# A change to a kernel

A Trainium2 kernel in Tile. Each change is traced through the code before it is run; then its result is given, and at the end why.

## The inputs

From the reference program:

~~~python
kernel_name = 'mk_conv_attn_hybrid_d4_conv_nchw128_0f295e'
~~~

The reference program's inputs, by name, type and shape:

~~~text
x: float32 [16, 128, 28, 28]
L0_conv_W: float32 [128, 128, 3, 3]
L1_conv_w1: float32 [128, 128, 3, 3]
L1_conv_w2: float32 [128, 128, 3, 3]
L1_conv_gamma1: float32 [128]
L1_conv_beta1: float32 [128]
L1_conv_mean1: float32 [128]
L1_conv_var1: float32 [128]
L1_conv_gamma2: float32 [128]
L1_conv_beta2: float32 [128]
L1_conv_mean2: float32 [128]
L1_conv_var2: float32 [128]
L2_attn_W: float32 [128, 128]
L2_attn_v: float32 [128]
L2_ffn_router_w: float32 [128, 8]
L2_ffn_router_b: float32 [8]
L2_ffn_expert_w: float32 [8, 128, 128]
L2_ffn_expert_b: float32 [8, 128]
L3_attn_W: float32 [384, 128]
L3_attn_b: float32 [384]
L3_ffn_sigma: float32 [16]
L3_ffn_phi: float32 [4096, 16]
L3_ffn_M_u: float32 [4, 3, 128, 128]
L3_ffn_M_phi_plus: float32 [4, 16, 128, 128]
L3_ffn_M_phi_minus: float32 [4, 16, 128, 128]
L3_ffn_log_weights: float32 [4]
L3_ffn_gumbel: float32 [4]
~~~

## The kernel

This version passes the check below. Parts that the changes do not touch are left out, as marked.

~~~python
from contextlib import ExitStack
import concourse.bass as bass
import concourse.tile as tile
from concourse import bass_isa, mybir
from concourse._compat import with_exitstack
from concourse.masks import make_identity
F32 = mybir.dt.float32
U8 = mybir.dt.uint8
AF = mybir.ActivationFunctionType
ALU = mybir.AluOpType
AX = mybir.AxisListType
PSUM = bass.MemoryType.PSUM
B, C, HW = 16, 128, 28
T = HW * HW
P = 128
PR, PC = 2 * HW + 4, HW + 2
OR = 2 * HW + 2
ROWS = [0, 14, 29, 43]
NCK = 14 * HW
TAPS = [(dy, dx) for dy in range(3) for dx in range(3)]
ACT_TAPS = [0, 2, 6, 8]
MAX_TAPS = [(1,), (3, 4), (5, 7)]
KINDS = [("a", 0), ("m", (1,)), ("a", 2), ("m", (3, 4)), ("a", 6), ("m", (5, 7)), ("a", 8)]
# ... lines 24 to 31 stand in the diff
NS = 4
NAR = 3
class Steps:
    def __init__(self, *gens):
        self.gens = [g for g in gens if g is not None]
    def step(self, n=1):
        while n and self.gens:
            try:
                next(self.gens[0])
                n -= 1
            except StopIteration:
                self.gens.pop(0)
    def drain(self):
        while self.gens:
            self.step()
def bc(ap, axis, n):
    ap = ap.unsqueeze(axis)
    return ap.to_broadcast([n if i == axis else s for i, s in enumerate(ap.shape)])
def rows_of(ap, n):
    return ap.unsqueeze(0).to_broadcast([n, ap.shape[0]])
@with_exitstack
def kernel_body(ctx: ExitStack, tc: tile.TileContext, a: dict, out: bass.AP):
    nc = tc.nc
    keep = ctx.enter_context(tc.tile_pool(name="keep", bufs=1))
    ident = keep.tile([P, P], F32, name="ident")
    make_identity(nc, ident)
    ones = keep.tile([P, P], F32, name="ones")
    nc.vector.memset(ones, 1.0)
    mhalf = keep.tile([P, NK], F32, name="mhalf")
    nc.vector.memset(mhalf, -0.5)
    levels = keep.tile([P, B, T], U8, name="levels")
    conv_layers(tc, a, levels, ident, ones, mhalf)
    token_layers(tc, a, out, levels, ident, ones, mhalf)
def rsqrt(nc, out, x, eps, mhalf):
    nc.vector.tensor_scalar(out, x, eps, None, ALU.add)
    nc.gpsimd.tensor_tensor(out, out, mhalf, ALU.pow)
@with_exitstack
def conv_layers(ctx, tc, a, levels, ident, ones, mhalf):
    nc = tc.nc
    const = ctx.enter_context(tc.tile_pool(name="a_const", bufs=1))
    xpool = ctx.enter_context(tc.tile_pool(name="a_x", bufs=2))
    small = ctx.enter_context(tc.tile_pool(name="a_small", bufs=2))
    abspool = ctx.enter_context(tc.tile_pool(name="a_abs", bufs=8))
    maxpool = ctx.enter_context(tc.tile_pool(name="a_max", bufs=8))
    ypool = ctx.enter_context(tc.tile_pool(name="a_y", bufs=3))
    psacc = ctx.enter_context(tc.tile_pool(name="a_acc", bufs=1, space=PSUM))
    psm = ctx.enter_context(tc.tile_pool(name="a_psm", bufs=4, space=PSUM))
    NP = B // 2
    def load_x(p):
        x = xpool.tile([P, 2, T], F32, tag="x", name=f"x{p}")
# ... lines 82 to 84 left out
    w0 = const.tile([P, 9, P], F32, name="w0")
    nc.scalar.dma_start(w0, a["L0_conv_W"])
    wq = {}
    for name in ("L1_conv_w1", "L1_conv_w2"):
        wq[name] = const.tile([P, 9, P], F32, name=name)
        nc.scalar.dma_start(wq[name], a[name])
    bnp = const.tile([P, 8], F32, name="bnp")
    for i, name in enumerate(("gamma1", "beta1", "mean1", "var1", "gamma2", "beta2", "mean2", "var2")):
        nc.sync.dma_start(bnp[:, i : i + 1], a["L1_conv_" + name].unsqueeze(1))
    sel = {}
    for name, factor in (("a", -1.0), ("m", -2.0)):
        sel[name] = const.tile([P, 63], F32, name="sel_" + name)
        nc.vector.memset(sel[name], 0.0)
        nc.vector.memset(sel[name][:, 31:32], factor)
    grp = const.tile([P, P], F32, name="grp")
    nc.gpsimd.memset(grp, 0.25)
    g3 = grp.rearrange("p (g c) -> p g c", c=4)
    nc.gpsimd.affine_select(out=g3, in_=g3, pattern=[[-4, 32], [0, 4]], base=0, channel_multiplier=1,
                            compare_op=ALU.is_ge, fill=0.0)
    nc.gpsimd.affine_select(out=g3, in_=g3, pattern=[[4, 32], [0, 4]], base=3, channel_multiplier=-1,
                            compare_op=ALU.is_ge, fill=0.0)
    pads = [const.tile([P, PR, PC], F32, name=f"pad{i}") for i in range(2)]
    x1p = const.tile([P, PR, PC], F32, name="x1p")
    q1p = const.tile([P, PR, PC], F32, name="q1p")
    for t in (*pads, x1p, q1p):
        nc.vector.memset(t, 0.0)
    nw0 = const.tile([P, 9, P], F32, name="nw0")
    nc.scalar.mul(nw0, w0, -1.0)
    wsum = const.tile([P, P], F32, name="wsum")
    flat = [k for ks in MAX_TAPS for k in ks]
    nc.vector.tensor_tensor(wsum, w0[:, flat[0], :], w0[:, flat[1], :], ALU.add)
    for k in flat[2:]:
        nc.vector.tensor_tensor(wsum, wsum, w0[:, k, :], ALU.add)
    sw_ps = psm.tile([P, 512], F32, tag="psm", name="sw_ps")
    nc.tensor.matmul(sw_ps[:, :1], wsum, ones[:, :1], start=True, stop=True)
    sw = const.tile([P, 1], F32, name="sw")
    nc.vector.tensor_copy(sw, sw_ps[:, :1])
    def quantized_weights():
        for name, w in wq.items():
            nc.scalar.activation(w, w, AF.Tanh)
            mx = small.tile([P, 1], F32, tag="mx", name="mx_" + name)
            nc.vector.tensor_reduce(mx, w.rearrange("p k f -> p (k f)"), AX.X, ALU.max, apply_absolute_value=True)
# ... lines 127 to 137 left out
    def norms():
        for i, unit in ((0, NLEV), (1, NLEV * NLEV)):
# ... lines 140 to 143 left out
            bias = const.tile([P, 1], F32, name=f"bias{i}")
# ... lines 145 to 151 left out
    def group_norm(p):
        x, pad = xs[p], pads[p % 2]
        stats = small.tile([P, 2, 2, 6], F32, tag="stats", name=f"stats{p}")
        mv = small.tile([P, 2, 2], F32, tag="mv", name=f"mv{p}")
        for im in range(2):
            for h in range(2):
                nc.vector.bn_stats(stats[:, im, h, :], x[:, im, h * NCK : (h + 1) * NCK])
            nc.vector.bn_aggr(mv[:, im, :], stats[:, im])
        yield
        ps = psm.tile([P, 512], F32, tag="psm", name=f"gm_ps{p}")
        nc.tensor.matmul(ps[:, :2], grp, mv[:, :, 0], start=True, stop=True)
        gm = small.tile([P, 2], F32, tag="gm", name=f"gm{p}")
        nc.vector.tensor_copy(gm, ps[:, :2])
        dev = small.tile([P, 2], F32, tag="dev", name=f"dev{p}")
        nc.vector.tensor_tensor(dev, mv[:, :, 0], gm, ALU.subtract)
        nc.vector.tensor_tensor(dev, dev, dev, ALU.mult)
        nc.vector.tensor_tensor(dev, dev, mv[:, :, 1], ALU.add)
        yield
        ps = psm.tile([P, 512], F32, tag="psm", name=f"gv_ps{p}")
        nc.tensor.matmul(ps[:, :2], grp, dev, start=True, stop=True)
        rstd = small.tile([P, 2], F32, tag="rstd", name=f"rstd{p}")
        rsqrt(nc, rstd, ps[:, :2], 1e-5, mhalf[:, :2])
        yield
        for im in range(2):
            nc.vector.tensor_scalar(
                inner(pad, im), x[:, im, :].rearrange("p (h w) -> p h w", w=HW),
                gm[:, im : im + 1], rstd[:, im : im + 1], ALU.subtract, ALU.mult,
            )
            yield
    def window(t, tap, row, n):
        dy, dx = TAPS[tap]
        return t[:, row + dy : row + dy + n, dx : dx + HW]
    def l1_distances(p, background):
        pad = pads[p % 2]
        accs = [psacc.tile([P, 512], F32, tag=f"acc{c}", name=f"acc{p}_{c}") for c in range(4)]
        for i, k in enumerate(flat):
            for c in range(4):
                nc.tensor.matmul(accs[c][:, :NCK], ones, window(pad, k, ROWS[c], 14), start=i == 0, stop=False)
        for m in range(32):
            for kind, taps in KINDS:
                made = []
                for j in range(4):
                    f = 32 * j + m
                    if kind == "a":
                        d = abspool.tile([P, OR, HW], F32, tag="abs", name=f"abs{p}_{f}_{taps}")
                        nc.scalar.activation(d, window(pad, taps, 0, OR), AF.Abs, bias=nw0[:, taps, f : f + 1])
                    else:
                        d = maxpool.tile([P, OR, HW], F32, tag="max", name=f"max{p}_{f}_{taps[0]}")
                        nc.vector.tensor_scalar(d, window(pad, taps[0], 0, OR), w0[:, taps[0], f : f + 1], None, ALU.max)
                        for k in taps[1:]:
                            nc.vector.scalar_tensor_tensor(
                                d, window(pad, k, 0, OR), w0[:, k, f : f + 1], d, ALU.max, ALU.add)
                    made.append(d)
# ... lines 205 to 213 left out
                background.step()
        background.drain()
        for c in range(4):
            im, r = divmod(ROWS[c], 29)
            nc.vector.scalar_tensor_tensor(
                inner(x1p, im)[:, r : r + 14, :], accs[c][:, :NCK].rearrange("p (h w) -> p h w", w=HW), sw,
                xs[p][:, im, r * HW : r * HW + NCK].rearrange("p (h w) -> p h w", w=HW), ALU.add, ALU.add,
            )
    def conv(src, w, c):
        ps = psm.tile([P, 512], F32, tag="psm", name="conv_ps")
        for i, k in enumerate(CONV_TAPS):
            nc.tensor.matmul(ps[:, :NCK], w[:, k, :], window(src, k, ROWS[c], 14),
                             start=i == 0, stop=i == len(CONV_TAPS) - 1)
        return ps
    def quantized_convs(p):
        for c in range(4):
            im, r = divmod(ROWS[c], 29)
            ps = conv(x1p, wq["L1_conv_w1"], c)
            y = ypool.tile([P, 14, HW], F32, tag="y", name=f"y1_{p}_{c}")
            yf = y.rearrange("p h w -> p (h w)")
            nc.scalar.activation(yf, ps[:, :NCK], AF.Relu, bias=bn[0][1], scale=bn[0][0])
            nc.vector.tensor_scalar(yf, yf, 1.0, NLEV, ALU.min, ALU.mult)
            nc.vector.tensor_scalar(inner(q1p, im)[:, r : r + 14, :], y, MAGIC, MAGIC, ALU.add, ALU.subtract)
            yield
        for c in range(4):
            im, r = divmod(ROWS[c], 29)
            ps = conv(q1p, wq["L1_conv_w2"], c)
            y = ypool.tile([P, 14, HW], F32, tag="y", name=f"y2_{p}_{c}")
            yf = y.rearrange("p h w -> p (h w)")
            nc.scalar.activation(yf, ps[:, :NCK], AF.Identity, bias=bn[1][1], scale=bn[1][0])
            nc.vector.tensor_tensor(y, y, inner(x1p, im)[:, r : r + 14, :], ALU.add)
            nc.vector.tensor_scalar(yf, yf, 0.0, 1.0, ALU.max, ALU.min)
            nc.vector.tensor_scalar(yf, yf, NLEV, MAGIC, ALU.mult, ALU.add)
            nc.vector.tensor_scalar(levels[:, 2 * p + im, r * HW : r * HW + NCK], yf, MAGIC, None, ALU.subtract)
            yield
    Steps(group_norm(0)).drain()
    for p in range(NP):
        if p + 1 < NP:
            xs[p + 1] = load_x(p + 1)
        l1_distances(p, Steps(
            *((quantized_weights(), norms()) if p == 0 else (quantized_convs(p - 1),)),
# ... lines 255 to 260 stand in the diff
    const = ctx.enter_context(tc.tile_pool(name="b_const", bufs=1))
# ... lines 262 to 268 stand in the diff
        return psm.tile([P, 512], F32, tag="psm", name=name)
    def load(name, shape, src, eng=None):
        t = const.tile(shape, F32, name=name)
        (eng or nc.sync).dma_start(t, src)
        return t
    wa = load("wa", [P, P], a["L2_attn_W"])
    vz = const.tile([P, 63], F32, name="vz")
# ... lines 276 to 282 stand in the diff
    for i in range(NT):
        nc.sync.dma_start(eb[NE * i : NE * i + NE, i, :], a["L2_ffn_expert_b"])
    wqkv = load("wqkv", [P, 3 * P], a["L3_attn_W"])
    bqk = const.tile([P, 2], F32, name="bqk")
    for i in range(2):
# ... lines 288 to 316 stand in the diff
    m_ar = const.tile([P, NAR, P], F32, name="m_ar")
    mask = const.tile([P, TH], F32, name="mask")
    def spectral_weights():
        lw = two.tile([P, NS], F32, tag="lw", name="lw")
        nc.sync.dma_start(lw, rows_of(a["L3_ffn_log_weights"], P))
        gu = two.tile([P, NS], F32, tag="gu", name="gu")
        nc.sync.dma_start(gu, rows_of(a["L3_ffn_gumbel"], P))
        sg = const.tile([P, NK], F32, name="sg")
        nc.sync.dma_start(sg, rows_of(a["L3_ffn_sigma"], P))
        quarter = const.tile([P, NK], F32, name="quarter")
        nc.vector.memset(quarter, 0.25)
        nc.gpsimd.tensor_tensor(sg, sg, quarter, ALU.pow)
        nc.vector.tensor_tensor(lw, lw, gu, ALU.add)
        s1 = two.tile([P, 1], F32, tag="s1", name="s1")
        nc.vector.tensor_reduce(s1, lw, AX.X, ALU.max)
        nc.vector.tensor_scalar(lw, lw, s1, None, ALU.subtract)
        nc.scalar.activation(lw, lw, AF.Exp)
        nc.vector.tensor_reduce(s1, lw, AX.X, ALU.add)
        nc.vector.reciprocal(s1, s1)
        soft = const.tile([P, NS], F32, name="soft")
        nc.vector.tensor_scalar(soft, lw, s1, None, ALU.mult)
        yield
        hard = const.tile([P, NS], F32, name="hard")
        nc.vector.tensor_reduce(s1, soft, AX.X, ALU.max)
        nc.vector.tensor_scalar(hard, soft, s1, None, ALU.is_equal)
        nc.vector.tensor_tensor(hard, hard, falling[:, :NS], ALU.mult)
        nc.vector.tensor_reduce(s1, hard, AX.X, ALU.max)
        nc.vector.tensor_scalar(hard, hard, s1, None, ALU.is_equal)
        w = const.tile([P, NS], F32, name="mix")
        nc.vector.tensor_tensor(w, hard, soft, ALU.subtract)
        nc.vector.tensor_tensor(w, w, soft, ALU.add)
        nc.vector.tensor_scalar(mask, ones[:, :1].to_broadcast([P, TH]), hard[:, 0:1], None, ALU.mult)
        for i in range(1, NS):
            nc.vector.tensor_scalar(mask[:, : TH >> i], mask[:, : TH >> i], hard[:, i : i + 1], None, ALU.add)
        yield
        def mixed(dst, src):
            nc.vector.tensor_scalar(dst, src[:, 0], w[:, 0:1], None, ALU.mult)
# ... lines 354 to 367 stand in the diff
                got.append(t)
            me, mo = m_even[:, k : k + 2, :], m_odd[:, k : k + 2, :]
            mixed(me, got[0])
            mixed(mo, got[1])
            yield
            s = bc(sg[:, k : k + 2], 2, P)
            dif = got[0][:, 0]
            nc.vector.tensor_tensor(dif, me, mo, ALU.subtract)
            nc.vector.tensor_tensor(me, me, mo, ALU.add)
# ... lines 377 to 492 stand in the diff
            n = min(3, NT - i0)
# ... lines 494 to 505 stand in the diff
                                               ALU.mult, ALU.add)
# ... lines 507 to 542 stand in the diff
                nc.vector.scalar_tensor_tensor(cur, pick, -2.0, cur, ALU.mult, ALU.add)
            picks.append(pick)
            yield
        nc.vector.tensor_tensor(den, den, r1, ALU.add)
# ... lines 547 to 656 stand in the diff
                s = 2 + par - j
                nc.tensor.matmul(acc[par][:, :TH], m_ar[:, j, :], ut[:, s : s + 2 * TH - 1 : 2],
                                 start=j == 0, stop=False)
            yield
        jobs = [(k, odd, par) for k in range(NK) for odd in range(2) for par in range(2)]
        def mix(job, u):
            k, odd, par = job
            to = par ^ odd
# ... lines 665 to 688 stand in the diff
            nc.vector.tensor_tensor(s, s, tt[:, par : par + 2 * TH - 1 : 2], ALU.add)
        nc.sync.dma_start(out[b], y)
        yield
    Steps(head(0)).drain()
    for b in range(B):
        prev = b - 1
        scores(
            b,
            Steps(attend(prev) if b else None),
            Steps(
                *((experts(prev), linear_attention(prev), spectral(prev)) if b else (spectral_weights(), bands())),
                head(b + 1) if b + 1 < B else None,
# ... lines 701 to 703 left out
def _laid_out(inputs):
    import numpy as np
    got = {k: np.asarray(v) for k, v in inputs.items()}
    got["x"] = got["x"].reshape(B, C, T)
    for name in ("L0_conv_W", "L1_conv_w1", "L1_conv_w2"):
        got[name] = got[name].transpose(1, 2, 3, 0).reshape(P, 9, P)
    got["L2_attn_W"] = got["L2_attn_W"].T
    got["L3_attn_W"] = got["L3_attn_W"].T
    phi = got["L3_ffn_phi"][:T].reshape(TH, 2, NK).transpose(1, 2, 0).reshape(2 * NK, TH)
    got["L3_ffn_phi"] = np.concatenate([np.zeros((2 * NK, HB - 1), phi.dtype), phi], axis=1)
    return {k: np.ascontiguousarray(v) for k, v in got.items()}
def kernel(**inputs):
    import concourse.bacc as _bacc
    from concourse.bass_utils import run_bass_kernel_spmd as _run
# ... lines 718 to 724 left out
    out = nc.dram_tensor("out_0_dram", (B, C, T), F32, kind="ExternalOutput").ap()
# ... lines 726 to 729 left out
~~~

## The check

Each version is built for the chip and then run in the instruction-level simulator with its race detector on. The run must end, and the outputs must be finite and agree with the reference within bounds. A version can fail by a data race, a semaphore race, a deadlock, NaN or inf, wrong values, a read of memory that it has not written, or a refusal by the build. The simulator fills memory that was never written with NaN and refuses most reads of bytes that still belong to an earlier tile. Tile gives a tile its slot at its first write; tiles of one tag take their slots in the order in which the code first writes them, while other ready work may be reordered; a deadlock over slots is found when the kernel is built.

## Change 1, to the kernel above

~~~diff
--- before.py
+++ after.py
@@ -24,8 +24,11 @@
 CONV_TAPS = [1, 2, 3, 4, 5, 6, 7]
 MAGIC = 12582912.0
 NLEV = 15.0
-TB, NT = 112, 7
-HB, NH = 98, 4
+TB, NT, Q = 112, 7, 28
+TW = NT * P
+HB = 98
+WIN = T // 2 + 2
+SPAN = T // 2 + TB
 TH = T // 2
 NE = 8
 NK = 16
@@ -255,6 +258,12 @@
             group_norm(p + 1) if p + 1 < NP else None,
         ))
     Steps(quantized_convs(NP - 1)).drain()
+def blk(ap, i):
+    return ap[:, i * P : (i + 1) * P]
+def cols(ap, lo, n):
+    return ap[:, lo // Q * 32 : (lo + n) // Q * 32].rearrange("p (n c) -> p n c", c=32)[:, :, :Q]
+def in_rows(ap):
+    return ap.rearrange("p (n c) -> p n c", c=Q)
 @with_exitstack
 def token_layers(ctx, tc, a, out, levels, ident, ones, mhalf):
     nc = tc.nc
@@ -262,7 +271,8 @@
     one = ctx.enter_context(tc.tile_pool(name="b_one", bufs=1))
     two = ctx.enter_context(tc.tile_pool(name="b_two", bufs=2))
     three = ctx.enter_context(tc.tile_pool(name="b_three", bufs=3))
-    pss = ctx.enter_context(tc.tile_pool(name="b_pss", bufs=1, space=PSUM))
+    ring = ctx.enter_context(tc.tile_pool(name="b_ring", bufs=4))
+    pss = ctx.enter_context(tc.tile_pool(name="b_pss", bufs=2, space=PSUM))
     psacc = ctx.enter_context(tc.tile_pool(name="b_psacc", bufs=2, space=PSUM))
     psm = ctx.enter_context(tc.tile_pool(name="b_psm", bufs=4, space=PSUM))
     def ps(name):
@@ -276,7 +286,7 @@
     nc.vector.memset(vz, 0.0)
     nc.sync.dma_start(vz[:, 31:32], a["L2_attn_v"].unsqueeze(1))
     rw = load("rw", [P, NE], a["L2_ffn_router_w"])
-    rb = load("rb", [TB, NE], rows_of(a["L2_ffn_router_b"], TB))
+    rb = load("rb", [P, NE], rows_of(a["L2_ffn_router_b"], P))
     ew = load("ew", [P, NE, P], a["L2_ffn_expert_w"].rearrange("e d c -> d e c"))
     eb = const.tile([P, NT, P], F32, name="eb")
     nc.vector.memset(eb, 0.0)
@@ -288,29 +298,54 @@
         nc.sync.dma_start(bqk[:, i : i + 1], a["L3_attn_b"][i * P : (i + 1) * P].unsqueeze(1))
     bqk1 = const.tile([P, 2], F32, name="bqk1")
     nc.vector.tensor_scalar(bqk1, bqk, 1.0, None, ALU.add)
-    bv = load("bv", [TB, P], rows_of(a["L3_attn_b"][2 * P : 3 * P], TB))
-    causal = const.tile([TB, TB], F32, name="causal")
+    bv = load("bv", [P, P], rows_of(a["L3_attn_b"][2 * P : 3 * P], P))
+    causal = const.tile([P, P], F32, name="causal")
     nc.gpsimd.memset(causal, 1.0)
-    nc.gpsimd.affine_select(out=causal, in_=causal, pattern=[[1, TB]], base=0, channel_multiplier=-1,
+    nc.gpsimd.affine_select(out=causal, in_=causal, pattern=[[1, P]], base=0, channel_multiplier=-1,
                             compare_op=ALU.is_ge, fill=0.0)
     falling = const.tile([P, NE], F32, name="falling")
     for e in range(NE):
         nc.vector.memset(falling[:, e : e + 1], float(NE - e))
-    band = const.tile([HB, 2 * NK, TH], F32, name="band")
-    flip = const.tile([HB, HB], F32, name="flip")
+    picks_tokens = const.tile([P, TB], F32, name="picks_tokens")
+    nc.vector.tensor_copy(picks_tokens.rearrange("p (q c) -> p q c", c=Q),
+                          ident.rearrange("p (q c) -> p q c", c=32)[:, :, :Q])
+    held = const.tile([P, 1], F32, name="held")
+    nc.vector.tensor_reduce(held, picks_tokens, AX.X, ALU.add)
+    nowhere = const.tile([P, 1], F32, name="nowhere")
+    nc.vector.tensor_scalar(nowhere, held, 1.0, 1e30, ALU.subtract, ALU.mult)
+    nc.vector.tensor_scalar(bv, bv, held, None, ALU.mult)
+    near = const.tile([P, SPAN], F32, name="near")
+    far = ring.tile([P, SPAN], F32, tag="th", name="far")
+    nc.gpsimd.memset(near, 0.0)
+    nc.gpsimd.memset(far, 0.0)
+    for q in range(4):
+        rows = slice(32 * q, 32 * q + 32)
+        for t, sign, base, op, fill in (
+            (near, 1, 0, ALU.not_equal, 0.5), (near, -1, 1, ALU.is_gt, 1.0),
+            (far, 1, -T // 2, ALU.not_equal, 0.5), (far, 1, -T // 2, ALU.is_ge, 1.0),
+        ):
+            nc.gpsimd.affine_select(out=t[rows], in_=t[rows], pattern=[[sign, SPAN]], base=base - sign * Q * q,
+                                    channel_multiplier=-sign, compare_op=op, fill=fill)
+    nc.vector.tensor_tensor(near, near, far, ALU.mult)
+    nc.vector.tensor_scalar(near, near, held, None, ALU.mult)
+    band = const.tile([P, 2 * NK, TH], F32, name="band")
+    flip = const.tile([P, P], F32, name="flip")
     nc.gpsimd.memset(flip, 0.0)
-    nc.gpsimd.affine_select(out=flip, in_=flip, pattern=[[1, HB]], base=1 - HB, channel_multiplier=1,
+    nc.gpsimd.affine_select(out=flip, in_=flip, pattern=[[1, P]], base=1 - P, channel_multiplier=1,
                             compare_op=ALU.not_equal, fill=1.0)
     def bands():
         phi = a["L3_ffn_phi"]
         row = phi.shape[1]
+        low = P - HB
         for r in range(0, 2 * NK, 2):
-            t = two.tile([HB, 2, TH], F32, tag="mload", name=f"band_in{r}")
-            nc.sync.dma_start(t, bass.AP(phi.tensor, r * row, [[1, HB], [row, 2], [1, TH]]))
+            t = ring.tile([P, 2, TH], F32, tag="th", name=f"band_in{r}")
+            nc.gpsimd.memset(t[:low, :, :low], 0.0)
+            nc.sync.dma_start(t[:low, :, low:], bass.AP(phi.tensor, r * row, [[1, low], [row, 2], [1, TH - low]]))
+            nc.sync.dma_start(t[low:], bass.AP(phi.tensor, r * row, [[1, HB], [row, 2], [1, TH]]))
             for k in range(2):
                 q = ps(f"band{r}")
-                nc.tensor.matmul(q[:HB, :TH], flip, t[:, k, :], start=True, stop=True)
-                nc.scalar.copy(band[:, r + k, :], q[:HB, :TH])
+                nc.tensor.matmul(q[:, :TH], flip, t[:, k, :], start=True, stop=True)
+                nc.scalar.copy(band[:, r + k, :], q[:, :TH])
             yield
     m_even = const.tile([P, NK, P], F32, name="m_even")
     m_odd = const.tile([P, NK, P], F32, name="m_odd")
@@ -354,14 +389,14 @@
             for i in range(1, NS):
                 nc.vector.scalar_tensor_tensor(dst, src[:, i], w[:, i : i + 1], dst, ALU.mult, ALU.add)
         for j in range(NAR):
-            t = two.tile([P, NS, 2, P], F32, tag="mload", name=f"m_ar{j}")
+            t = ring.tile([P, NS, 2, P], F32, tag="th", name=f"m_ar{j}")
             nc.sync.dma_start(t[:, :, 0, :], a["L3_ffn_M_u"][:, j].rearrange("s d e -> d s e"))
             mixed(m_ar[:, j, :], t[:, :, 0, :])
         yield
         for k in range(0, NK, 2):
             got = []
             for name in ("plus", "minus"):
-                t = two.tile([P, NS, 2, P], F32, tag="mload", name=f"m_{name}{k}")
+                t = ring.tile([P, NS, 2, P], F32, tag="th", name=f"m_{name}{k}")
                 for i in range(NS):
                     nc.sync.dma_start(
                         t[:, i], a["L3_ffn_M_phi_" + name][i, k : k + 2].rearrange("k d e -> d k e"))
@@ -377,116 +412,146 @@
             nc.vector.tensor_tensor(me, me, s, ALU.mult)
             nc.vector.tensor_tensor(mo, dif, s, ALU.mult)
             yield
+    n1s = [const.tile([P, NT, P + 1], F32, name=f"n1_{i}") for i in range(2)]
+    for t in n1s:
+        nc.vector.memset(t[:, :, P : P + 1], 1.0)
+    vx = const.tile([P, NT, P + 1], F32, name="vx")
+    nc.vector.tensor_copy(vx[:, :, P : P + 1], bc(held, 1, NT))
+    ut = const.tile([P, 2 + 8 * P], F32, name="ut")
+    nc.gpsimd.memset(ut, 0.0)
+    sc = const.tile([P, NT, TW], F32, name="sc")
+    nc.gpsimd.memset(sc, 0.0)
+    xt, qt, kt = (const.tile([P, TW], F32, name=name) for name in ("xt", "qt", "kt"))
+    for t in (xt, qt, kt):
+        nc.gpsimd.memset(t, 0.0)
     def layer_norm(dst, t, eps, name):
-        stats = two.tile([TB, NT, 6], F32, tag="ln_stats", name="st_" + name)
-        mv = two.tile([TB, NT, 2], F32, tag="ln_mv", name="mv_" + name)
+        stats = two.tile([P, NT, 6], F32, tag="ln_stats", name="st_" + name)
+        mv = two.tile([P, NT, 2], F32, tag="ln_mv", name="mv_" + name)
         for i in range(NT):
             nc.vector.bn_stats(stats[:, i, :], t[:, i, :])
             nc.vector.bn_aggr(mv[:, i, :], stats[:, i, :])
-        yield
-        rstd = two.tile([TB, NT], F32, tag="ln_rstd", name="rs_" + name)
-        rsqrt(nc, rstd, mv[:, :, 1], eps, mhalf[:TB, :NT])
+        rstd = two.tile([P, NT], F32, tag="ln_rstd", name="rs_" + name)
+        rsqrt(nc, rstd, mv[:, :, 1], eps, mhalf[:, :NT])
+        yield
         yield
         for i in range(NT):
             nc.vector.tensor_scalar(dst[:, i, :], t[:, i, :], mv[:, i, 0:1], rstd[:, i : i + 1],
                                     ALU.subtract, ALU.mult)
         yield
+    def later(jobs, lag):
+        for s in range(len(jobs) + lag):
+            if s < len(jobs):
+                jobs[s][0]()
+            if s >= lag:
+                jobs[s - lag][1]()
+            yield
     def to_channels(dst, t, name):
+        jobs = []
         for i0 in range(0, NT, 4):
             n = min(4, NT - i0)
-            q = ps("tc_" + name)
-            for i in range(n):
-                nc.tensor.transpose(q[:, i * TB : (i + 1) * TB], t[:, i0 + i, :P], ident[:TB, :TB])
-            nc.scalar.copy(dst[:, i0 * TB : (i0 + n) * TB], q[:, : n * TB])
-            yield
+            def first(i0=i0, n=n, got={}):
+                q = got[i0] = ps("tc_" + name)
+                for i in range(n):
+                    nc.tensor.transpose(blk(q, i), t[:, i0 + i, :P], ident)
+            def second(i0=i0, n=n, got=first.__defaults__[2]):
+                nc.scalar.copy(dst(i0 * TB, n * TB), cols(got[i0], 0, n * TB))
+            jobs.append((first, second))
+        yield from later(jobs, 2)
     def to_tokens(dst, t, name):
+        jobs = []
         for i0 in range(0, NT, 4):
             n = min(4, NT - i0)
-            q = ps("tt_" + name)
-            for i in range(n):
-                nc.tensor.transpose(q[:TB, i * P : (i + 1) * P], t[:, (i0 + i) * TB : (i0 + i + 1) * TB], ident)
-            nc.scalar.copy(dst[:, i0 : i0 + n, :P], q[:TB, : n * P].rearrange("p (n c) -> p n c", c=P))
-            yield
+            def first(i0=i0, n=n, got={}):
+                q = got[i0] = ps("tt_" + name)
+                for i in range(n):
+                    nc.tensor.transpose(q[:, i * P : (i + 1) * P], blk(t, i0 + i), ident)
+            def second(i0=i0, n=n, got=first.__defaults__[2]):
+                nc.scalar.copy(dst[:, i0 : i0 + n, :P], got[i0][:, : n * P].rearrange("p (n c) -> p n c", c=P))
+            jobs.append((first, second))
+        yield from later(jobs, 2)
     state = {}
     def head(b):
-        xc = one.tile([P, T], F32, tag="xc", name=f"xc{b}")
-        nc.vector.tensor_scalar(xc, levels[:, b, :], 1.0 / NLEV, None, ALU.mult)
-        t = two.tile([TB, NT, P], F32, tag="t", name=f"t{b}")
-        yield from to_tokens(t, xc, f"x{b}")
-        n1 = two.tile([TB, NT, P + 1], F32, tag="n1", name=f"n1_{b}")
-        nc.vector.memset(n1[:, :, P : P + 1], 1.0)
+        nc.vector.tensor_scalar(cols(xt, 0, T), in_rows(levels[:, b, :]), 1.0 / NLEV, None, ALU.mult)
+        t = two.tile([P, NT, P], F32, tag="t", name=f"t{b}")
+        yield from to_tokens(t, xt, f"x{b}")
+        n1 = n1s[b % 2]
         yield from layer_norm(n1[:, :, :P], t, 1e-5, f"a{b}")
-        n1t = one.tile([P, T], F32, tag="xc", name=f"n1t{b}")
-        yield from to_channels(n1t, n1, f"n1{b}")
-        wi = two.tile([P, T], F32, tag="wi", name=f"wi{b}")
+        n1t = one.tile([P, T], F32, tag="tt", name=f"n1t{b}")
+        yield from to_channels(lambda lo, n: in_rows(n1t[:, lo : lo + n]), n1, f"n1{b}")
+        wi = two.tile([P, T + SPAN], F32, tag="wi", name=f"wi{b}")
         for h in range(2):
             q = ps(f"wi{b}")
             nc.tensor.matmul(q[:, :TH], wa, n1t[:, h * TH : (h + 1) * TH], start=True, stop=True)
+            yield
+            yield
             nc.scalar.copy(wi[:, h * TH : (h + 1) * TH], q[:, :TH])
-            yield
+        nc.vector.tensor_copy(wi[:, T:], wi[:, :SPAN])
         state[b] = t, n1, wi
     def scores(b, first, rest):
         wi = state[b][2]
-        units = sum(28 * (2 if NT - ib > 4 else 1) for ib in range(NT))
-        done = 0
-        sc = None
         for ib in range(NT):
-            n = (NT - ib) * TB
-            nch = 2 if n > 512 else 1
-            w = n // nch
-            sp = pss.tile([P, 2, 512], F32, tag="sp", name=f"sp{b}_{ib}")
-            for m in range(32):
-                js = [j for j in range(4) if 32 * j + m < TB]
-                for c in range(nch):
-                    lo = ib * TB + c * w
-                    th = three.tile([P, 4, 448], F32, tag="th", name=f"th{b}_{ib}_{m}_{c}", bufs=4)
-                    for k, j in enumerate(js):
-                        i = ib * TB + 32 * j + m
-                        nc.vector.tensor_scalar(th[:, k, :w], wi[:, lo : lo + w], wi[:, i : i + 1], None, ALU.add)
-                    nc.scalar.activation(th[:, : len(js), :w], th[:, : len(js), :w], AF.Tanh)
-                    for k, j in enumerate(js):
-                        nc.tensor.matmul(
-                            sp[32 * j : 32 * j + 32, c, :w], vz[:, 31 - m : 63 - m], th[:, k, :w],
-                            start=m == 0, stop=m == (15 if j == 3 else 31),
-                        )
-                    done += 1
-                    if first.gens:
-                        first.step()
-                    elif done % 2:
-                        rest.step()
+            sp = pss.tile([P, 512], F32, tag="sp", name=f"sp{b}_{ib}")
+            units = [(0, (0, 1), SPAN + 2), (0, (2, 3), SPAN + 2)] + [(m, (0, 1, 2, 3), WIN) for m in range(1, Q)]
+            for n, (m, js, w) in enumerate(units):
+                th = ring.tile([P, 4, WIN], F32, tag="th", name=f"th{b}_{ib}_{n}")
+                if m == 0:
+                    th = th.rearrange("p a b -> p (a b)")[:, : 2 * w].rearrange("p (a b) -> p a b", b=w)
+                for k, j in enumerate(js):
+                    i = ib * TB + Q * j + m
+                    lo = i if m else ib * TB
+                    nc.vector.tensor_scalar(th[:, k, :], wi[:, lo : lo + w], wi[:, i : i + 1], None, ALU.add)
+                nc.scalar.activation(th, th, AF.Tanh)
+                for k, j in enumerate(js):
+                    lo = Q * j + m if m else 0
+                    nc.tensor.matmul(
+                        sp[32 * j : 32 * j + 32, lo : lo + w], vz[:, 31 - m : 63 - m], th[:, k, :],
+                        start=m == 0, stop=m == Q - 1, skip_group_check=True,
+                    )
+                if first.gens:
+                    first.step(2)
+                else:
+                    rest.step()
             first.drain()
-            if sc is None:
-                sc = one.tile([TB, NT, T], F32, tag="sc", name=f"sc{b}")
-            for c in range(nch):
-                lo = ib * TB + c * w
-                nc.vector.tensor_copy(sc[:, ib, lo : lo + w], sp[:TB, c, :w])
-            for j0 in range(ib + 1, NT, 4):
-                nb = min(4, NT - j0)
-                q = ps(f"mir{b}")
-                for k in range(nb):
-                    nc.tensor.transpose(q[:TB, k * TB : (k + 1) * TB],
-                                        sc[:, ib, (j0 + k) * TB : (j0 + k + 1) * TB], ident[:TB, :TB])
-                nc.vector.tensor_copy(sc[:, j0 : j0 + nb, ib * TB : (ib + 1) * TB],
-                                      q[:TB, : nb * TB].rearrange("p (n c) -> p n c", c=TB))
+            lo = ib * TB
+            n = min(SPAN, T - lo)
+            row = sc[:, ib, :]
+            nc.vector.tensor_tensor(cols(row, lo, n), in_rows(sp[:, :n]), in_rows(near[:, :n]), ALU.mult)
+            if n < SPAN:
+                nc.vector.tensor_tensor(cols(row, 0, SPAN - n), in_rows(sp[:, n:SPAN]), in_rows(near[:, n:]), ALU.mult)
         rest.drain()
-        state[b] = *state[b][:2], sc
+    def mirrored(jobs, name):
+        def first(n0, got={}):
+            q = got[n0] = ps(f"mir_{name}")
+            for k, (r, c, _) in enumerate(jobs[n0 : n0 + 4]):
+                nc.tensor.transpose(blk(q, k), blk(sc[:, r, :], c), ident)
+        def second(n0, got=first.__defaults__[0]):
+            for k, (r, c, adds) in enumerate(jobs[n0 : n0 + 4]):
+                d, s = cols(sc[:, c, :], r * TB, TB), cols(got[n0], k * TB, TB)
+                if adds:
+                    nc.vector.tensor_tensor(d[:adds], d[:adds], s[:adds], ALU.add)
+                else:
+                    nc.vector.tensor_copy(d, s)
+        yield from later([(lambda n0=n0: first(n0), lambda n0=n0: second(n0)) for n0 in range(0, len(jobs), 4)], 2)
     def attend(b):
-        t, n1, sc = state[b]
-        mx = two.tile([TB, NT], F32, tag="mx", name=f"mx{b}")
+        t, n1 = state[b][:2]
+        yield from mirrored([(r, r, P) for r in range(NT)] + [(r, (r + 4) % NT, P // 2) for r in range(NT)], f"a{b}")
+        yield from mirrored([(r, (r + d) % NT, 0) for d in (1, 2, 3) for r in range(NT)], f"b{b}")
+        mx = two.tile([P, NT], F32, tag="mx", name=f"mx{b}")
         for i in range(NT):
-            nc.vector.tensor_reduce(mx[:, i : i + 1], sc[:, i, :], AX.X, ALU.max)
-            yield
-        dg = one.tile([TB, NT, TB], F32, tag="dg", name=f"dg{b}")
-        nc.vector.tensor_tensor(dg, bc(ident[:TB, :TB], 1, NT), bc(mx, 2, TB), ALU.mult)
+            nc.vector.tensor_reduce(mx[:, i : i + 1], cols(sc[:, i, :], 0, T), AX.XY, ALU.max)
+            yield
+        dg = one.tile([P, NT, P], F32, tag="up", name=f"dg{b}")
+        nc.vector.tensor_tensor(dg[:, :, :TB], bc(picks_tokens, 1, NT), bc(mx, 2, TB), ALU.mult)
         yield
         for i0 in range(0, NT, 4):
             n = min(4, NT - i0)
             q = ps(f"mb{b}")
-            nc.tensor.matmul(q[:TB, : n * TB], ones[:TB, :TB], dg[:, i0 : i0 + n, :], start=True, stop=True)
+            nc.tensor.matmul(q[:, : n * TB], ones, dg[:, i0 : i0 + n, :TB], start=True, stop=True)
+            yield
             for k in range(NT):
-                s = sc[:, k, i0 * TB : (i0 + n) * TB]
-                nc.vector.tensor_tensor(s, s, q[:TB, : n * TB], ALU.subtract)
-                nc.scalar.activation(s, s, AF.Exp)
+                s = cols(sc[:, k, :], i0 * TB, n * TB)
+                nc.vector.tensor_tensor(s, s, in_rows(q[:, : n * TB]), ALU.subtract)
+                nc.scalar.activation(s, s, AF.Exp, bias=nowhere)
                 if k % 2:
                     yield
         for i0 in range(0, NT, 3):
@@ -494,12 +559,11 @@
             q = ps(f"av{b}")
             for i in range(n):
                 for k in range(NT):
-                    nc.tensor.matmul(q[:TB, i * (P + 1) : (i + 1) * (P + 1)],
-                                     sc[:, k, (i0 + i) * TB : (i0 + i + 1) * TB], n1[:, k, :],
+                    nc.tensor.matmul(q[:, i * (P + 1) : (i + 1) * (P + 1)], blk(sc[:, k, :], i0 + i), n1[:, k, :],
                                      start=k == 0, stop=k == NT - 1)
                 yield
-            qv = q[:TB, : n * (P + 1)].rearrange("p (n c) -> p n c", c=P + 1)
-            rd = two.tile([TB, 3], F32, tag="rd", name=f"rd{b}_{i0}")
+            qv = q[:, : n * (P + 1)].rearrange("p (n c) -> p n c", c=P + 1)
+            rd = two.tile([P, 3], F32, tag="rd", name=f"rd{b}_{i0}")
             nc.vector.reciprocal(rd[:, :n], qv[:, :, P])
             for i in range(n):
                 nc.vector.scalar_tensor_tensor(t[:, i0 + i, :], qv[:, i, :P], rd[:, i : i + 1], t[:, i0 + i, :],
@@ -507,36 +571,36 @@
             yield
     def experts(b):
         t = state[b][0]
-        n2 = one.tile([TB, NT, P], F32, tag="ln", name=f"n2_{b}")
+        n2 = one.tile([P, NT, P], F32, tag="ln", name=f"n2_{b}")
         yield from layer_norm(n2, t, 1e-5, f"f{b}")
-        n2t = one.tile([P, T], F32, tag="lnt", name=f"n2t{b}")
-        yield from to_channels(n2t, n2, f"n2{b}")
+        yield from to_channels(lambda lo, n: cols(xt, lo, n), n2, f"n2{b}")
         q = ps(f"lg{b}")
         for i in range(NT):
-            nc.tensor.matmul(q[:TB, i * NE : (i + 1) * NE], n2t[:, i * TB : (i + 1) * TB], rw, start=True, stop=True)
-        pr = one.tile([TB, NT, NE], F32, tag="pr", name=f"pr{b}")
-        nc.vector.tensor_tensor(pr, q[:TB, : NT * NE].rearrange("p (n e) -> p n e", e=NE), bc(rb, 1, NT), ALU.add)
-        yield
-        r1 = one.tile([TB, NT], F32, tag="r1", name=f"r1_{b}")
+            nc.tensor.matmul(q[:, i * NE : (i + 1) * NE], blk(xt, i), rw, start=True, stop=True)
+        yield
+        pr = one.tile([P, NT, NE], F32, tag="pr", name=f"pr{b}")
+        nc.vector.tensor_tensor(pr, q[:, : NT * NE].rearrange("p (n e) -> p n e", e=NE), bc(rb, 1, NT), ALU.add)
+        r1 = one.tile([P, NT], F32, tag="r1", name=f"r1_{b}")
         nc.vector.tensor_reduce(r1, pr, AX.X, ALU.max)
         nc.vector.tensor_tensor(pr, pr, bc(r1, 2, NE), ALU.subtract)
         nc.scalar.activation(pr, pr, AF.Exp)
+        yield
         nc.vector.tensor_reduce(r1, pr, AX.X, ALU.add)
         nc.vector.reciprocal(r1, r1)
         nc.vector.tensor_tensor(pr, pr, bc(r1, 2, NE), ALU.mult)
         yield
-        fall = bc(falling[:TB, :], 1, NT)
-        cur = one.tile([TB, NT, NE], F32, tag="cur", name=f"cur{b}")
+        fall = bc(falling, 1, NT)
+        cur = one.tile([P, NT, NE], F32, tag="cur", name=f"cur{b}")
         nc.vector.tensor_copy(cur, pr)
         picks = []
-        den = one.tile([TB, NT], F32, tag="den", name=f"den{b}")
+        den = one.tile([P, NT], F32, tag="den", name=f"den{b}")
         for k in range(2):
-            pick = one.tile([TB, NT, NE], F32, tag=f"pick{k}", name=f"pick{k}_{b}")
+            pick = one.tile([P, NT, NE], F32, tag=f"pick{k}", name=f"pick{k}_{b}")
             top = den if k == 0 else r1
             nc.vector.tensor_reduce(top, cur, AX.X, ALU.max)
             nc.vector.tensor_tensor(pick, cur, bc(top, 2, NE), ALU.is_equal)
             nc.vector.tensor_tensor(pick, pick, fall, ALU.mult)
-            r2 = one.tile([TB, NT], F32, tag="r2", name=f"r2_{b}_{k}")
+            r2 = one.tile([P, NT], F32, tag="r2", name=f"r2_{b}_{k}")
             nc.vector.tensor_reduce(r2, pick, AX.X, ALU.max)
             nc.vector.tensor_tensor(pick, pick, bc(r2, 2, NE), ALU.is_equal)
             if k == 0:
@@ -547,110 +611,107 @@
         nc.vector.reciprocal(den, den)
         nc.vector.tensor_tensor(picks[0], picks[0], picks[1], ALU.add)
         nc.vector.tensor_tensor(pr, pr, bc(den, 2, NE), ALU.mult)
-        gate = one.tile([TB, P], F32, tag="gate", name=f"gate{b}")
+        gate = one.tile([P, P], F32, tag="gate", name=f"gate{b}")
         nc.vector.memset(gate, 0.0)
         g3 = gate[:, : NT * NE].rearrange("p (n e) -> p n e", e=NE)
         nc.vector.tensor_tensor(g3, pr, picks[0], ALU.mult)
         yield
         q = ps(f"gt{b}")
-        nc.tensor.transpose(q[:, :TB], gate, ident[:TB, :TB])
-        gt = one.tile([P, TB], F32, tag="gt", name=f"gt{b}")
-        nc.scalar.copy(gt, q[:, :TB])
+        nc.tensor.transpose(q[:, :P], gate, ident)
+        yield
+        gt = one.tile([P, P], F32, tag="gt", name=f"gt{b}")
+        nc.scalar.copy(gt, q[:, :P])
         yield
         for i in range(NT):
             q = ps(f"eb{b}")
-            nc.tensor.matmul(q[:TB, :P], gt, eb[:, i, :], start=True, stop=True)
-            nc.vector.tensor_tensor(t[:, i, :], t[:, i, :], q[:TB, :P], ALU.add)
-            yield
+            nc.tensor.matmul(q[:, :P], gt, eb[:, i, :], start=True, stop=True)
+            qs = []
             for h in range(2):
-                q = ps(f"ex{b}")
-                nc.tensor.matmul(q[:TB, :], n2t[:, i * TB : (i + 1) * TB], ew[:, 4 * h : 4 * h + 4, :],
-                                 start=True, stop=True)
+                qs.append(ps(f"ex{b}"))
+                nc.tensor.matmul(qs[h], blk(xt, i), ew[:, 4 * h : 4 * h + 4, :], start=True, stop=True)
+            yield
+            nc.vector.tensor_tensor(t[:, i, :], t[:, i, :], q[:, :P], ALU.add)
+            for h in range(2):
                 for e in range(4):
                     g = i * NE + 4 * h + e
-                    nc.vector.scalar_tensor_tensor(t[:, i, :], q[:TB, e * P : (e + 1) * P], gate[:, g : g + 1],
+                    nc.vector.scalar_tensor_tensor(t[:, i, :], qs[h][:, e * P : (e + 1) * P], gate[:, g : g + 1],
                                                    t[:, i, :], ALU.mult, ALU.add)
                 yield
     def linear_attention(b):
         t = state[b][0]
-        n3 = one.tile([TB, NT, P], F32, tag="ln", name=f"n3_{b}")
+        n3 = one.tile([P, NT, P], F32, tag="ln", name=f"n3_{b}")
         yield from layer_norm(n3, t, 1e-5, f"l{b}")
-        n3t = one.tile([P, T], F32, tag="lnt", name=f"n3t{b}")
-        yield from to_channels(n3t, n3, f"n3{b}")
-        qk = []
-        for i in range(2):
-            d = one.tile([P, T], F32, tag=f"qk{i}", name=f"qk{i}_{b}")
+        yield from to_channels(lambda lo, n: cols(xt, lo, n), n3, f"n3{b}")
+        for i, d in ((0, qt), (1, kt)):
             for h in range(2):
                 q = ps(f"qk{b}")
-                nc.tensor.matmul(q[:, :TH], wqkv[:, i * P : (i + 1) * P], n3t[:, h * TH : (h + 1) * TH],
+                nc.tensor.matmul(q[:, :TH], wqkv[:, i * P : (i + 1) * P], cols(xt, h * TH, TH),
                                  start=True, stop=True)
-                s = d[:, h * TH : (h + 1) * TH]
-                nc.vector.tensor_scalar(s, q[:, :TH], bqk[:, i : i + 1], 0.0, ALU.add, ALU.min)
+                yield
+                s, z = cols(d, h * TH, TH), in_rows(q[:, :TH])
+                nc.vector.tensor_scalar(s, z, bqk[:, i : i + 1], 0.0, ALU.add, ALU.min)
                 nc.scalar.activation(s, s, AF.Exp)
-                nc.vector.scalar_tensor_tensor(s, q[:, :TH], bqk1[:, i : i + 1], s, ALU.add, ALU.max)
                 yield
-            qk.append(d)
-        qt, kt = qk
-        vx = one.tile([TB, NT, P + 1], F32, tag="vx", name=f"vx{b}")
-        nc.vector.memset(vx[:, :, P : P + 1], 1.0)
+                nc.vector.scalar_tensor_tensor(s, z, bqk1[:, i : i + 1], s, ALU.add, ALU.max)
         for i0 in range(0, NT, 4):
             n = min(4, NT - i0)
             q = ps(f"v{b}")
             for i in range(n):
-                nc.tensor.matmul(q[:TB, i * P : (i + 1) * P], n3t[:, (i0 + i) * TB : (i0 + i + 1) * TB],
-                                 wqkv[:, 2 * P :], start=True, stop=True)
-            nc.vector.tensor_tensor(vx[:, i0 : i0 + n, :P], q[:TB, : n * P].rearrange("p (n c) -> p n c", c=P),
-                                    bc(bv, 1, n), ALU.add)
-            yield
-        kk = one.tile([TB, NT, P], F32, tag="ln", name=f"kk{b}")
+                nc.tensor.matmul(q[:, i * P : (i + 1) * P], blk(xt, i0 + i), wqkv[:, 2 * P :],
+                                 start=True, stop=True)
+            yield
+            nc.vector.scalar_tensor_tensor(vx[:, i0 : i0 + n, :P], q[:, : n * P].rearrange("p (n c) -> p n c", c=P),
+                                           held, bc(bv, 1, n), ALU.mult, ALU.add)
+            yield
+        kk = one.tile([P, NT, P], F32, tag="ln", name=f"kk{b}")
         yield from to_tokens(kk, kt, f"k{b}")
-        at = one.tile([TB, NT, TB], F32, tag="dg", name=f"at{b}")
+        at = one.tile([P, NT, P], F32, tag="up", name=f"at{b}")
         for i0 in range(0, NT, 4):
             n = min(4, NT - i0)
             q = ps(f"at{b}")
             for i in range(n):
-                cols = slice((i0 + i) * TB, (i0 + i + 1) * TB)
-                nc.tensor.matmul(q[:TB, i * TB : (i + 1) * TB], kt[:, cols], qt[:, cols], start=True, stop=True)
-            nc.vector.tensor_tensor(at[:, i0 : i0 + n, :], q[:TB, : n * TB].rearrange("p (n c) -> p n c", c=TB),
+                nc.tensor.matmul(q[:, i * P : (i + 1) * P], blk(kt, i0 + i), blk(qt, i0 + i),
+                                 start=True, stop=True)
+            yield
+            nc.vector.tensor_tensor(at[:, i0 : i0 + n, :], q[:, : n * P].rearrange("p (n c) -> p n c", c=P),
                                     bc(causal, 1, n), ALU.mult)
             yield
         kv = None
         for i in range(NT):
             q = ps(f"nu{b}")
-            nc.tensor.matmul(q[:TB, : P + 1], at[:, i, :], vx[:, i, :], start=True, stop=kv is None)
+            nc.tensor.matmul(q[:, : P + 1], at[:, i, :], vx[:, i, :], start=True, stop=kv is None)
             if kv is not None:
-                nc.tensor.matmul(q[:TB, : P + 1], qt[:, i * TB : (i + 1) * TB], kv, start=False, stop=True)
-            rd = two.tile([TB, 1], F32, tag="rd1", name=f"rd1_{b}_{i}")
-            nc.vector.tensor_scalar(rd, q[:TB, P : P + 1], 1e-6, None, ALU.add)
-            nc.vector.reciprocal(rd, rd)
-            nc.vector.scalar_tensor_tensor(t[:, i, :], q[:TB, :P], rd, t[:, i, :], ALU.mult, ALU.add)
+                nc.tensor.matmul(q[:, : P + 1], blk(qt, i), kv, start=False, stop=True)
             if i + 1 < NT:
-                q = ps(f"kv{b}")
-                nc.tensor.matmul(q[:, : P + 1], kk[:, i, :], vx[:, i, :], start=True, stop=True)
+                q2 = ps(f"kv{b}")
+                nc.tensor.matmul(q2[:, : P + 1], kk[:, i, :], vx[:, i, :], start=True, stop=True)
+            yield
+            if i + 1 < NT:
                 new = two.tile([P, P + 1], F32, tag="kv", name=f"kv{b}_{i}")
                 if kv is None:
-                    nc.vector.tensor_copy(new, q[:, : P + 1])
+                    nc.vector.tensor_copy(new, q2[:, : P + 1])
                 else:
-                    nc.vector.tensor_tensor(new, q[:, : P + 1], kv, ALU.add)
+                    nc.vector.tensor_tensor(new, q2[:, : P + 1], kv, ALU.add)
                 kv = new
-            yield
+            rd = two.tile([P, 1], F32, tag="rd1", name=f"rd1_{b}_{i}")
+            nc.vector.tensor_scalar(rd, q[:, P : P + 1], 1e-6, None, ALU.add)
+            nc.vector.reciprocal(rd, rd)
+            nc.vector.scalar_tensor_tensor(t[:, i, :], q[:, :P], rd, t[:, i, :], ALU.mult, ALU.add)
     def spectral(b):
         t = state[b][0]
-        n4 = one.tile([TB, NT, P], F32, tag="ln", name=f"n4_{b}")
+        n4 = one.tile([P, NT, P], F32, tag="ln", name=f"n4_{b}")
         yield from layer_norm(n4, t, 1e-5, f"s{b}")
-        ut = one.tile([P, T + 2], F32, tag="qk1", name=f"ut{b}")
-        nc.vector.memset(ut[:, 0:2], 0.0)
-        yield from to_channels(ut[:, 2:], n4, f"n4{b}")
-        tt = one.tile([P, T], F32, tag="lnt", name=f"tt{b}")
-        yield from to_channels(tt, t, f"t3{b}")
-        up = one.tile([HB, 2, NH, P], F32, tag="up", name=f"up{b}")
+        yield from to_channels(lambda lo, n: in_rows(ut[:, 2 + lo : 2 + lo + n]), n4, f"n4{b}")
+        tt = one.tile([P, T], F32, tag="tt", name=f"tt{b}")
+        yield from to_channels(lambda lo, n: in_rows(tt[:, lo : lo + n]), t, f"t3{b}")
+        up = one.tile([P, 2, 4, P], F32, tag="up", name=f"up{b}")
         for par in range(2):
             q = ps(f"up{b}")
-            for i in range(NH):
-                s = 2 + par + 2 * HB * i
-                nc.tensor.transpose(q[:HB, i * P : (i + 1) * P], ut[:, s : s + 2 * HB - 1 : 2], ident)
-            nc.scalar.copy(up[:, par], q[:HB, :].rearrange("p (n c) -> p n c", c=P))
-            yield
+            for i in range(4):
+                s = 2 + par + 2 * P * i
+                nc.tensor.transpose(q[:, i * P : (i + 1) * P], ut[:, s : s + 2 * P - 1 : 2], ident)
+            yield
+            nc.scalar.copy(up[:, par], q.rearrange("p (n c) -> p n c", c=P))
         acc = [psacc.tile([P, 512], F32, tag="acc", name=f"acc{b}_{par}") for par in range(2)]
         for par in range(2):
             for j in range(NAR):
@@ -665,24 +726,25 @@
             lag = odd and par
             nc.tensor.matmul(acc[to][:, lag:TH], (m_odd if odd else m_even)[:, k, :], u[:, : TH - lag],
                              start=False, stop=k == NK - 1 and odd == 1)
-        held = {}
+        held_ = {}
         for n in range(len(jobs) + 2):
             if n < len(jobs):
                 k, odd, par = jobs[n]
                 q = ps(f"u{b}")
-                for i in range(NH):
-                    nc.tensor.matmul(q[:, HB * i : TH], up[:, par, i, :], band[:, odd * NK + k, : TH - HB * i],
-                                     start=i == 0, stop=i == NH - 1)
+                for i in range(4):
+                    w = TH - P * i
+                    nc.tensor.matmul(q[:, P * i : TH], up[:, par, i, :], band[:, odd * NK + k, :w],
+                                     start=i == 0, stop=i == 3)
             if 2 <= n:
-                mix(jobs[n - 2], held.pop(n - 2)[1])
+                mix(jobs[n - 2], held_.pop(n - 2)[1])
             if 1 <= n <= len(jobs):
                 u = three.tile([P, TH], F32, tag="u", name=f"u{b}_{n - 1}")
-                nc.scalar.copy(u, held[n - 1][0][:, :TH])
-                held[n - 1] = None, u
+                nc.scalar.copy(u, held_[n - 1][0][:, :TH])
+                held_[n - 1] = None, u
             if n < len(jobs):
-                held[n] = q, None
-            yield
-        y = one.tile([P, T], F32, tag="qk0", name=f"y{b}")
+                held_[n] = q, None
+            yield
+        y = one.tile([P, T], F32, tag="up", name=f"y{b}")
         for par in range(2):
             s = y[:, par : par + 2 * TH - 1 : 2]
             nc.vector.tensor_tensor(s, acc[par][:, :TH], mask, ALU.mult)
~~~

### Trace

1. The hunks in order.
 - Constants: NT=7 stays, Q=28, TW=896, HB=98, WIN=394, SPAN=504. NH goes.
 - Helpers `blk`, `cols`, `in_rows`: tokens in groups of 28 inside 32 columns.
 - Pools: new `b_ring` (4 slots, tag "th"). `b_pss` becomes 2 bufs of one bank.
 - Constants on 128 partitions: `rb`, `bv`, `causal`, new `picks_tokens`, `held`, `nowhere`, `near`, `band` and `flip` widened.
 - `bands` and `spectral_weights` load through "th".
 - Persistent `n1s`, `vx`, `ut`, `sc`, `xt`, `qt`, `kt`.
 - `later` gives transposes a lag of 2. `head` uses `xt` and an extended `wi`.
 - `scores` computes offsets 0..393 only. `mirrored` fills the rest. `attend`, `experts`, `linear_attention` and `spectral` work on 128 rows with 4 pad rows per quadrant. "up" is shared by dg, at, up and y.

2. PSUM: `sp` 2×1 bank, `acc` 2, `psm` 4, in all 8 of 8. `later` with lag 2 holds three psm tiles, and `experts` holds `q` plus two `qs`. `Steps` runs one generator at a time, so at most three of four slots are pinned. No slot cycle.

3. SBUF bytes per partition.
 - keep: 512+512+64+12544 = 13632.
 - b_const: 11116 up to `falling`; 456 for picks_tokens, held and nowhere; near 2016; band 50176; flip 512; m_even and m_odd 16384; m_ar 1536; mask 1568; small 176; n1s 7224; vx 3612; ut 4104; sc 25088; xt, qt and kt 10752. Sum 134720.
 - one: tt 3136, up 4096, ln 3584, small 2004, in all 12820.
 - two: 9584×2 = 19168. three: 1568×3 = 4704. ring: 6304×4 = 25216.
 - Total 210260, about 556 more with 32-byte rounding: 210816. The Trainium skill's SBUF page gives about 208 KiB usable, 212992. It fits by some 2 KiB.

4. `scores` indices. For m=0, w=506, two js need 1012 of 1576 floats of `th`. `wi` reads end at 672+506=1178, and for m=27, j=3, ib=6 at 783+394=1177; `wi` has 1288 columns, the last 504 written by `tensor_copy(wi[:, T:], wi[:, :SPAN])`. Inside bounds.

5. Does every accumulated column have its bit set? m=0 writes columns 0..505 of each quadrant with `start`, before m=1. The PSUM page makes a first_mm clear per bank and quadrant, so each j has its own group. Later windows end at 84+27+394=505. Rows 28..31 receive zeros from `vz`. Closed; `skip_group_check=True` covers the partial stop.

6. Weights. With x the column and r=28q+m, `near` becomes 0 for x<r, 0.5 at x=r and 1 after. `far` is 1 below offset 392, 0.5 at it and 0 beyond. The product is then multiplied by `held`. This takes the select's partition number relative to the slice; the Trainium skill does not say. On that reading each pair gets weight 1 in total once both halves are added.

7. Mirror. Row block r holds blocks r..r+3 and half of r+4. Jobs `(r, r, P)` add the transpose of the diagonal. Jobs `(r, (r + 4) % NT, P // 2)` add into block (c, c+3) for 64 rows; the other rows would have offset at least 448+56-111=393, weight 0. The second pass copies (r, r+d) to (r+d, r) for d=1,2,3 after the first pass ends. Reads cover +1..+3 and writes +4..+6, so they are disjoint. All 49 blocks are filled.

8. Is `sc` free when `scores(b)` writes it? `first.drain()` completes attend(b-1) in program order before the first write, and Tile tracks the accesses. `n1s[(b+1)%2]` is rewritten by head(b+1), which follows attend(b-1) in the same `scores` call. Closed.

9. Ring order: `got[0]` pins one slot across a yield, one `th` is live, and four exist. The release of `got` depends on mixing, not on a later `th`. "up": the last read of `up` is in the final job's matmul, then `y` is written. No cycle.

10. `bands`: rows 0..29 have columns 0..29 zeroed and 30..391 loaded; rows 30..127 are fully loaded, the last read at index 97+391=488 of a row of 489. `ut` has 1026 columns; the last slice starts at 771 and ends at 1026. The tail was zeroed. Closed.

11. Pad rows into attention. `xt` pads are 0, so `t` pads are 0, and `layer_norm` gives 0 × eps^-0.5 = 0. Keys: `bias=nowhere` is -1e30 on pad rows, so exp gives 0. Pad key rows are finite.

12. Pad columns (queries) of `sc`. Who writes columns 28..31 of each group? `nc.gpsimd.memset(sc, 0.0)` writes them once. The writes in `scores` go through `cols(row, ...)`; those in `mirrored` through `d = cols(sc[:, c, :], r * TB, TB)`; subtract and Exp act on `s = cols(sc[:, k, :], ...)`. `cols` ends in `[:, :, :Q]`, so all skip them. They stay exactly 0 and never become exp of anything.

13. What does the value matmul give there? `nc.tensor.matmul(q[:, i * (P + 1) : ...], blk(sc[:, k, :], i0 + i), n1[:, k, :], ...)` takes all 128 columns of the block as the stationary operand. Output partition 28 is the sum over k of column 28 times `n1`, where `n1` is finite and its last column is 1. Over k=0..6 the sum is 0, for the numerator and for column P. The same holds on partitions 29..31, 60..63, 92..95 and 124..127.

14. Next, `nc.vector.reciprocal(rd[:, :n], qv[:, :, P])` runs on all 128 partitions with no added epsilon: 1/0 = inf on 16 partitions. Then `scalar_tensor_tensor(t[:, i0 + i, :], qv[:, i, :P], rd[:, i : i + 1], t..., ALU.mult, ...)` forms 0 × inf = NaN and adds `t`, so the pad rows of `t` become NaN. First trip: attend(0), i0=0, inside scores(1).

15. Is it hidden later? `linear_attention` adds 1e-6 before its reciprocal and is safe on its own, but `attend` has no such term. `experts` normalises `t` and transposes it; `cols` drops the pad columns, so a pure data-moving transpose might keep NaN out of the result, while a multiply by the identity would spread it through the block. Either way inf in `rd` and NaN in `t` exist on the way.

16. Forecast: the space, slot, bounds and mirror checks close. The one certain fault is the reciprocal of an exact zero denominator on the pad query rows, met on every schedule in the first `attend`. The expected failure is inf/NaN. A smaller chance remains that the check only looks at outputs and the transposes keep the pads apart.

Verdict before the run: it produces NaN or inf (chance of passing: 16 in 100).

### Result

The version produced NaN or inf.

~~~text
NonfiniteError: rd0_0_49448 has 16 nonfinite elements, 12.5%
~~~

## Trying a fix

Steps 12 to 14 of the trace already found this fault. The message's `rd0_0` is the `rd` tile of `attend(0)` at `i0=0`; its 16 nonfinite elements are the four pad rows of each of four quadrants, 12.5% of 128. The denominator needs a positive floor before `reciprocal`.

~~~diff
--- before.py
+++ after.py
@@ -565,5 +565,6 @@
             qv = q[:, : n * (P + 1)].rearrange("p (n c) -> p n c", c=P + 1)
             rd = two.tile([P, 3], F32, tag="rd", name=f"rd{b}_{i0}")
-            nc.vector.reciprocal(rd[:, :n], qv[:, :, P])
+            nc.vector.tensor_scalar(rd[:, :n], qv[:, :, P], 1e-6, None, ALU.max)
+            nc.vector.reciprocal(rd[:, :n], rd[:, :n])
             for i in range(n):
                 nc.vector.scalar_tensor_tensor(t[:, i0 + i, :], qv[:, i, :P], rd[:, i : i + 1], t[:, i0 + i, :],
~~~

Pad query rows now get 1/1e-6, a finite number, times a zero numerator, so `t` stays 0 there. Real columns hold a term near exp(0) = 1, so the floor leaves them alone. The denominator in `linear_attention` already has 1e-6 added, and the variances have eps. No tile or slot is added. What remains is a fault in the later stages, which the failing run had not reached, or wrong values from the partition-sliced selects of `near`. Chance of passing: 84 in 100.

The patched version passed the check.

The pass confirms the floor before the reciprocal and reaches the later stages that the failing run had not; the patched version was not run on a chip. The patch cures the fault: the pad denominators stay zero in PSUM, but their reciprocal is finite. It gives up no overlap and no part of the change, at the price of one more Vector instruction per group.

## Why change 1 failed

The rule is that, to pass this check, a reciprocal needs a nonzero operand on every partition whose result is used, pad rows included; it comes from the code and the message. Before the change these lines had no pad rows: the tiles and the PSUM slices stopped at `TB`, and each query's denominator held its own maximum's exp(0).

Harm on a chip is unclear: `cols` drops the pads of `t`, so NaN there reaches a real token only if a transpose mixes it across tokens.

The trace in hindsight. Steps 12 to 14 decided it, and they hold. Step 1 is false in "`scores` computes offsets 0..393 only": that holds for m=1..27, while the m=0 units use w=506 from the block start, as step 4 itself uses. The space sum of step 3 recounts to 210260. Step 6 rested on a guess about the select's partition number; the pass of the patched version supports it, and supports the space, slot and mirror steps in the simulator. Step 14's NaN in `t` was not seen, since the failing run stopped at `rd`. Step 15's doubt about transposes stays open for the chip.

To carry over. When a change pads tokens inside a matmul's stationary operand, follow the pad columns to the output partitions and check every reciprocal there for an exact zero denominator; masking the pad keys does not cover the pad queries.
